# Rescheduling of the first query pair: row maxima inside the inverse-std chain, projections on banks 6 and 7, low half of w2 on GpSimd

A Trainium2 kernel in raw Bass, reviewed for correctness before it was run.

## The reference

~~~python
import numpy as np
import jax
import jax.numpy as jnp
def _softmax(x, axis=-1):
    return jax.nn.softmax(x, axis=axis)
def _gelu(x):
    return jax.nn.gelu(x, approximate=True)
def _silu(x):
    return jax.nn.silu(x)
def _sigmoid(x):
    return jax.nn.sigmoid(x)
def _layernorm(x, axis=-1, eps=1e-05):
    m = jnp.mean(x, axis=axis, keepdims=True)
    v = jnp.var(x, axis=axis, keepdims=True)
    return (x - m) / jnp.sqrt(v + eps)
def _scatter_add(tgt, idx, src, axis=0):
    return tgt.at[idx].add(src)
def _segment_sum(src, seg, n):
    return jax.ops.segment_sum(src, seg, n)
kernel_name = 'mk_xattn_seq_d1_seqx_r4_086c36'
def setup_inputs(seed: int=0):
    np.random.seed(seed)
    _w = jnp.asarray
    def _rec_inputs():
        import jax
        import jax.numpy as jnp
        _rk = jax.random.key(seed)
        x = -0.0002928 + 1 * jax.random.normal(jax.random.fold_in(_rk, 1), (8, 256, 256), jnp.float32)
        _lenS = 256 - jax.random.randint(jax.random.fold_in(_rk, 7), (8,), 0, max(1, 256 // 4) + 1, jnp.int32)
        _lenS2 = 77 - jax.random.randint(jax.random.fold_in(_rk, 8), (8,), 0, max(1, 77 // 4) + 1, jnp.int32)
        _ctx_1024P = jax.random.normal(jax.random.fold_in(_rk, 11), (8, 16, 256), jnp.float32)
        _ctx_1024c = jax.random.dirichlet(jax.random.fold_in(_rk, 511), 0.3 * jnp.ones((16,), jnp.float32), (8, 77))
        _ctx_1024t = jnp.einsum('bsk,bkd->bsd', _ctx_1024c, _ctx_1024P)
        _ctx_1024t = _ctx_1024t * jax.lax.rsqrt(jnp.mean(jnp.square(_ctx_1024t)) + 1e-12) * 0.953939
        ctx_1024 = 4.13588e-05 + 0.999923 * (_ctx_1024t + 0.3 * jax.random.normal(jax.random.fold_in(_rk, 611), (8, 77, 256), jnp.float32))
        return (x, ctx_1024)
    x, ctx_1024 = _rec_inputs()
    def _L0_xattn_setup():
        import jax, jax.numpy as jnp
        import numpy as np
        E = 256
        H = 16
        HD = E // H
        EPS = 1e-05
        def _layer_norm(x, g, b):
            mu = jnp.mean(x, axis=-1, keepdims=True)
            var = jnp.var(x, axis=-1, keepdims=True)
            return (x - mu) * jax.lax.rsqrt(var + EPS) * g + b
        key = jax.random.key(seed)
        ks = jax.random.split(key, 16)
        s = 0.02
        inp = {'query': jax.random.normal(ks[0], (4, 256, E), jnp.float32), 'key': jax.random.normal(ks[1], (4, 512, E), jnp.float32), 'value': jax.random.normal(ks[2], (4, 512, E), jnp.float32), 'wq': jax.random.normal(ks[3], (E, E), jnp.float32) * s, 'bq': jnp.zeros((E,), jnp.float32), 'wk': jax.random.normal(ks[4], (E, E), jnp.float32) * s, 'bk': jnp.zeros((E,), jnp.float32), 'wv': jax.random.normal(ks[5], (E, E), jnp.float32) * s, 'bv': jnp.zeros((E,), jnp.float32), 'wo': jax.random.normal(ks[6], (E, E), jnp.float32) * s, 'bo': jnp.zeros((E,), jnp.float32), 'ln1_g': jnp.ones((E,), jnp.float32), 'ln1_b': jnp.zeros((E,), jnp.float32), 'ln2_g': jnp.ones((E,), jnp.float32), 'ln2_b': jnp.zeros((E,), jnp.float32), 'w1': jax.random.normal(ks[7], (E, 4 * E), jnp.float32) * s, 'b1': jnp.zeros((4 * E,), jnp.float32), 'w2': jax.random.normal(ks[8], (4 * E, E), jnp.float32) * s, 'b2': jnp.zeros((E,), jnp.float32)}
        return inp
    _L0_xattn_all = _L0_xattn_setup()
    _L0_xattn_in = {k: v for k, v in _L0_xattn_all.items() if k in ('wq', 'bq', 'wk', 'bk', 'wv', 'bv', 'wo', 'bo', 'ln1_g', 'ln1_b', 'ln2_g', 'ln2_b', 'w1', 'b1', 'w2', 'b2')}
    del _L0_xattn_all
    return {'x': x, 'ctx_1024': ctx_1024, 'L0_xattn_wq': _L0_xattn_in['wq'], 'L0_xattn_bq': _L0_xattn_in['bq'], 'L0_xattn_wk': _L0_xattn_in['wk'], 'L0_xattn_bk': _L0_xattn_in['bk'], 'L0_xattn_wv': _L0_xattn_in['wv'], 'L0_xattn_bv': _L0_xattn_in['bv'], 'L0_xattn_wo': _L0_xattn_in['wo'], 'L0_xattn_bo': _L0_xattn_in['bo'], 'L0_xattn_ln1_g': _L0_xattn_in['ln1_g'], 'L0_xattn_ln1_b': _L0_xattn_in['ln1_b'], 'L0_xattn_ln2_g': _L0_xattn_in['ln2_g'], 'L0_xattn_ln2_b': _L0_xattn_in['ln2_b'], 'L0_xattn_w1': _L0_xattn_in['w1'], 'L0_xattn_b1': _L0_xattn_in['b1'], 'L0_xattn_w2': _L0_xattn_in['w2'], 'L0_xattn_b2': _L0_xattn_in['b2']}
def reference(x, ctx_1024, L0_xattn_wq, L0_xattn_bq, L0_xattn_wk, L0_xattn_bk, L0_xattn_wv, L0_xattn_bv, L0_xattn_wo, L0_xattn_bo, L0_xattn_ln1_g, L0_xattn_ln1_b, L0_xattn_ln2_g, L0_xattn_ln2_b, L0_xattn_w1, L0_xattn_b1, L0_xattn_w2, L0_xattn_b2):
    import jax
    import jax.numpy as jnp
    def _L0_xattn_ref(query, key, value, wq, bq, wk, bk, wv, bv, wo, bo, ln1_g, ln1_b, ln2_g, ln2_b, w1, b1, w2, b2):
        import jax, jax.numpy as jnp
        import numpy as np
        E = 256
        H = 16
        HD = E // H
        EPS = 1e-05
        def _layer_norm(x, g, b):
            mu = jnp.mean(x, axis=-1, keepdims=True)
            var = jnp.var(x, axis=-1, keepdims=True)
            return (x - mu) * jax.lax.rsqrt(var + EPS) * g + b
        B, Sq, _ = query.shape
        Sk = key.shape[1]
        residual = query
        qn = _layer_norm(query, ln1_g, ln1_b)
        kn = _layer_norm(key, ln1_g, ln1_b)
        vn = _layer_norm(value, ln1_g, ln1_b)
        Q = (qn @ wq + bq).reshape(B, Sq, H, HD)
        K = (kn @ wk + bk).reshape(B, Sk, H, HD)
        V = (vn @ wv + bv).reshape(B, Sk, H, HD)
        scores = jnp.einsum('bqhd,bkhd->bhqk', Q, K) / jnp.sqrt(jnp.float32(HD))
        attn = jax.nn.softmax(scores, axis=-1)
        out = jnp.einsum('bhqk,bkhd->bqhd', attn, V).reshape(B, Sq, E)
        out = out @ wo + bo
        x = residual + out
        residual2 = x
        y = _layer_norm(x, ln2_g, ln2_b)
        y = jax.nn.gelu(y @ w1 + b1, approximate=False)
        y = y @ w2 + b2
        return residual2 + y
    x = _L0_xattn_ref(x, ctx_1024, ctx_1024, L0_xattn_wq, L0_xattn_bq, L0_xattn_wk, L0_xattn_bk, L0_xattn_wv, L0_xattn_bv, L0_xattn_wo, L0_xattn_bo, L0_xattn_ln1_g, L0_xattn_ln1_b, L0_xattn_ln2_g, L0_xattn_ln2_b, L0_xattn_w1, L0_xattn_b1, L0_xattn_w2, L0_xattn_b2)
    return x
_drawn_inputs = setup_inputs
def setup_inputs(seed=0):
    import zlib
    import numpy as np
    out = dict(_drawn_inputs(seed))
    spreads = {'L0_xattn_bq': (0.0, 0.8),
     'L0_xattn_bk': (0.0, 0.8),
     'L0_xattn_bv': (0.0, 0.1),
     'L0_xattn_bo': (0.0, 0.1),
     'L0_xattn_ln1_g': (1.0, 0.6),
     'L0_xattn_ln1_b': (0.0, 0.775),
     'L0_xattn_ln2_g': (1.0, 0.6),
     'L0_xattn_ln2_b': (0.0, 0.673),
     'L0_xattn_b1': (0.0, 0.1),
     'L0_xattn_b2': (0.0, 0.1)}
    factors = {'L0_xattn_wq': 8.0, 'L0_xattn_wk': 8.0}
    for name, (base, spread) in spreads.items():
        noise = np.random.default_rng([zlib.crc32(name.encode()), seed]).standard_normal(out[name].shape)
        drawn = base * np.exp(spread * noise) if base else spread * noise
        out[name] = jnp.asarray(drawn.astype(out[name].dtype))
    for name, factor in factors.items():
        out[name] = (out[name] * factor).astype(out[name].dtype)
    return out
~~~

## The kernel before

This version passed the check below.

Parts that the change does not touch are left out, as marked.

~~~python
import concourse.bass as bass
from concourse import mybir
from contextlib import ExitStack
def xattn_block_kernel(nc, x, ctx_in, wq, wk, wv, wo, w1, w2, columns, rows, out):
    f32, f16, i32 = mybir.dt.float32, mybir.dt.float16, mybir.dt.int32
    ALU, ACT, AX = mybir.AluOpType, mybir.ActivationFunctionType, mybir.AxisListType
    NBATCH, SQ, E = x.shape
    SK = ctx_in.shape[1]
    F = w1.shape[1]
    H = 16
    HD = E // H
    P = 128
    KT = E // P
    MT = F // P
    PAIRS = NBATCH // 2
    TOK = 2 * SQ
    TT = TOK // P
    NTOK = NBATCH * SQ
    CTOK = NBATCH * SK
    CSTART = [0, 128, 256, 384, CTOK - P]
    CTT = len(CSTART)
    CCH = CTOK // 2
    SK2 = 2 * SK
    NG = H // 2
    FILLS = [(0, 1, 2), (3, 4, 5), (6, 7)]
    NF = len(FILLS) * TT
    EPS = 1e-5
    SEL = 32768.0
    RSQRT_SEED = float(0x5F3759DF)
    NEWTON = 3
    GD = 4
    REST = (PAIRS - 2) * TT
    W1_BIAS = 400
    K_BANKS = (6, 7, 4, 5)
    CONSTS = 13
# ... lines 36 to 42 left out
    with stack:
        def sb(name, shape, dt):
            return stack.enter_context(nc.sbuf_tensor(name, shape, dt))
        def sem(name):
            return stack.enter_context(nc.semaphore(name))
# ... lines 48 to 83 left out
        COL = {"q": 0, "k": 1, "v": 2, "1": 3, "o": 4, "2": 5}
# ... lines 85 to 130 left out
        bank = stack.enter_context(nc.psum_tensor("bank", [P, 8, 512], f32))
# ... lines 132 to 140 left out
        consts_ready = sem("consts_ready")
        lnb_rep_ready = sem("lnb_rep_ready")
        ln_step = {n: sem(f"ln_step_{n}") for n in ("c", "1", "rest", "2")}
        hat_ready = {n: sem(f"hat_ready_{n}") for n in ("c", "1", "2")}
        hi_ready = {n: sem(f"hi_ready_{n}") for n in ("c", "1", "2", "o")}
        rest_ready = sem("rest_ready")
        centred = sem("centred")
        lo_ready = {n: sem(f"lo_ready_{n}") for n in ("c", "1", "2", "o")}
        cT_done, cT_hi, cT_lo = sem("cT_done"), sem("cT_hi"), sem("cT_lo")
        bias_mm = {"a": sem("bias_mm_a"), "b": sem("bias_mm_b")}
        gained = {"a": sem("gained_a_ready"), "b": sem("gained_b_ready")}
        amax_ready = {"a": sem("amax_ready_a"), "b": sem("amax_ready_b")}
        amax_shared = {"a": sem("amax_shared_a"), "b": sem("amax_shared_b")}
        scale_step = {"a": sem("scale_step_a"), "b": sem("scale_step_b")}
        scales_ready = {"a": sem("scales_ready_a"), "b": sem("scales_ready_b")}
        whi_ready = {n: sem(f"whi_{n}") for n in wraw}
        wlo_ready = {n: sem(f"wlo_{n}") for n in wraw}
        k_mm, khi_ready, klo_ready = sem("k_mm"), sem("khi_ready"), sem("klo_ready")
        kpack_loaded = sem("kpack_loaded")
        v_mm, v_copied, v_ready = sem("v_mm"), sem("v_copied"), sem("v_ready")
        kcur_ready, vcur_ready = sem("kcur_ready"), sem("vcur_ready")
        xres_ready, x1res_ready = sem("xres_ready"), sem("x1res_ready")
        xT_done, xT_ready = sem("xT_done"), sem("xT_ready")
        q_done, qhi_ready, qlo_ready = sem("q_done"), sem("qhi_ready"), sem("qlo_ready")
        qpack_ready = sem("qpack_ready")
        s_done, smax_ready = sem("s_done"), sem("smax_ready")
        mhi_ready, m_ready, mT_done, mT_copied, m_rows = [sem(n) for n in (
            "mhi_ready", "m_ready", "mT_done", "mT_copied", "m_rows")]
        st_done, exp_done = sem("st_done"), sem("exp_done")
        pv_done, oT_ready = sem("pv_done"), sem("oT_ready")
        on_done, rden_ready, onat_ready = sem("on_done"), sem("rden_ready"), sem("onat_ready")
        onT_done, onT_first, onT_second = sem("onT_done"), sem("onT_first"), sem("onT_second")
        wo_done, x1_ready = sem("wo_done"), sem("x1_ready")
        yT_done, yT_first, yT_second = sem("yT_done"), sem("yT_first"), sem("yT_second")
        f1_done, gelu_done, ghi_ready, glo_ready = [sem(n) for n in ("f1_done", "gelu_done", "ghi_ready", "glo_ready")]
        f2_done, out_ready, out_stored = sem("f2_done"), sem("out_ready"), sem("out_stored")
        block = stack.enter_context(nc.Block())
# ... lines 178 to 182 left out
        def _(sp):
# ... lines 184 to 187 left out
            for n, w in (("k", wk), ("v", wv), ("q", wq)):
                sp.dma_start(wraw[n][:, :, :], w.rearrange("(c p) n -> p c n", p=P)).then_inc(ld_w[n], 16)
            sp.dma_start(x_sb[:, 0:TT, :], x_t[:, 0:TT, :]).then_inc(ld_x[0], 16)
            sp.dma_start(wraw["1"][:, :, :], w1.rearrange("(c p) n -> p c n", p=P)).then_inc(ld_w["1"], 16)
            for hh in range(2):
                for c1 in range(2):
                    src = wo.rearrange("(c k h r) n -> c h r k n", c=2, k=2, h=2)[c1, hh]
                    at = hh * 64 + c1 * 32
                    sp.dma_start(wraw["o"][at:at + 32, :, :], src).then_inc(ld_w["o"], 16)
            sp.dma_start(wraw["2"][:, :, :], w2.rearrange("(c p) n -> p c n", p=P)).then_inc(ld_w["2"], 16)
            for i in range(1, PAIRS):
                sp.dma_start(x_sb[:, i * TT:(i + 1) * TT, :], x_t[:, i * TT:(i + 1) * TT, :]).then_inc(ld_x[i], 16)
            for part, src in ((0, k_hi), (1, k_lo)):
                sp.wait_ge((khi_ready, klo_ready)[part], 2 * KT)
# ... lines 202 to 205 left out
            def pack_q(a):
                wait(sp, st_done, a * NG)
                for part, src in ((0, q_hi), (1, q_lo)):
                    sp.wait_ge((qhi_ready, qlo_ready)[part], a * KT + KT)
                    for role in ((0, 2) if part == 0 else (1,)):
                        for j in range(4):
# ... lines 212 to 227 left out
        def _(pool):
# ... lines 229 to 250 left out
            def share_magnitudes(g):
                pool.wait_ge(amax_ready[g], 6 if g == "a" else 4)
                pool.partition_all_reduce(amax_all[g][:, :], amax[g][:, :], P,
                                          bass.bass_isa.ReduceOp.max).then_inc(amax_shared[g], 1)
                pool.wait_ge(amax_shared[g], 1)
            def copy_v(a):
# ... lines 257 to 263 left out
                pool.tensor_tensor(x_res[:, :, :], x_sb[:, bass.ds(a * TT, TT), :],
                                   brow["o"][:, None, :].broadcast_to([P, TT, E]), ALU.add).then_inc(xres_ready, 1)
                pool.wait_ge(xres_ready, a + 1)
            def x1_with_bias(a):
                pool.wait_ge(x1_ready, a * TT + TT)
                wait(pool, out_stored, a * TT * 16)
                pool.tensor_tensor(x1_res[:, :, :], x1[:, :, :],
                                   brow["2"][:, None, :].broadcast_to([P, TT, E]), ALU.add).then_inc(x1res_ready, 1)
                pool.wait_ge(x1res_ready, a + 1)
            def normalise_x(a):
                pool.wait_ge(hi_ready["1"], a)
                pool.wait_ge(lo_ready["1"], a)
                pool.tensor_tensor(x_hat[:, :, :], x_sb[:, bass.ds(a * TT, TT), :],
                                   ln_buf["rest"]["mean"][:, bass.ds((a - 2) * TT, TT), None].broadcast_to([P, TT, E]),
                                   ALU.subtract).then_inc(centred, 1)
                pool.wait_ge(centred, a - 1)
                pool.tensor_tensor(x_hat[:, :, :], x_hat[:, :, :],
                                   ln_buf["rest"]["y"][:, bass.ds((a - 2) * TT, TT), None].broadcast_to([P, TT, E]),
                                   ALU.mult).then_inc(hat_ready["1"], 1)
                pool.wait_ge(hat_ready["1"], a + 1)
                pool.wait_ge(xT_done, 2 * a)
                pool.tensor_tensor(x_parts[:, 0], x_hat[:, :, :], zero[:, :, None].broadcast_to([P, TT, E]), ALU.add)\
                    .then_inc(hi_ready["1"], 1)
                pool.wait_ge(hi_ready["1"], a + 1)
                pool.tensor_tensor(x_parts[:, 1], x_hat[:, :, :], x_parts[:, 0], ALU.subtract)\
                    .then_inc(lo_ready["1"], 1)
                pool.wait_ge(lo_ready["1"], a + 1)
            share_magnitudes("a")
            share_magnitudes("b")
            for b in range(NBATCH // 2):
                pool.wait_ge(v_copied, b + 1)
                pool.tensor_tensor(v_all[:, 2 * b:2 * b + 2, :], v_all[:, 2 * b:2 * b + 2, :],
                                   bv_scaled[0:SK, None, :].broadcast_to([SK, 2, E]), ALU.add).then_inc(v_ready, 1)
                pool.wait_ge(v_ready, b + 1)
            pool.wait_ge(ld_rows, 16)
            for i in range(PAIRS):
                pool.wait_ge(ld_x[i], 16)
            copy_v(0)
            copy_v(1)
            normalise_x(2)
            x1_with_bias(0)
            copy_v(2)
            with pool.Fori(0, PAIRS - 3) as i:
                normalise_x(i + 3)
                x1_with_bias(i + 1)
                copy_v(i + 3)
            x1_with_bias(PAIRS - 2)
            x1_with_bias(PAIRS - 1)
        @block.scalar
        def _(act):
            def hi_part(n, a, src, dst):
                act.wait_ge(hat_ready[n], a + 1)
                act.activation(dst[:, 0], src[:, :, :], ACT.Copy).then_inc(hi_ready[n], 1)
            act.dma_start(cols[:, :], columns).then_inc(ld_cols, 16)
            act.dma_start(brows[:, :, :], rows.partition_broadcast(P)).then_inc(ld_rows, 16)
            act.wait_ge(pool_const, CONSTS)
            act.activation(k_cur[96:128, :, :], selector[96:128, :, None].broadcast_to([32, H, SK2]),
# ... lines 321 to 328 left out
            def weight_hi(n):
                act.activation(wp[n][:, 0], wraw[n][:, :, :], ACT.Copy, scale=scale_up[:, COL[n]:COL[n] + 1])\
                    .then_inc(whi_ready[n], 1)
            act.wait_ge(scales_ready["a"], 1)
            act.wait_ge(gained["a"], 3 * KT)
# ... lines 334 to 347 left out
            for c in range(KT):
                act.activation(wraw["1"][:, c, :], wraw["1"][:, c, :], ACT.Copy, scale=lng[2][:, c:c + 1])\
                    .then_inc(gained["b"], 1)
            def queries_hi(a, first=4):
                wait(act, qpack_ready, a * 12 * 16)
                act.wait_ge(q_done, a * KT + 1)
                act.activation(q_hi[:, 0, :], bank[:, first, :], ACT.Identity, bias=bscaled["q"][:, 0:1])\
                    .then_inc(qhi_ready, 1)
            def exps(a, s0, s1):
                for s in range(s0, s1):
                    act.wait_ge(st_done, a * NG + s + 1)
                    b0 = 2 * (s % 2)
                    act.activation(probs[:, 2 * s:2 * s + 2, :], bank[0:SK, b0:b0 + 2, :], ACT.Exp,
                                   scale=sc_exp[0:SK, :]).then_inc(exp_done, 1)
            def back(a):
                for t in range(TT):
                    act.wait_ge(onat_ready, TT * a + t + 1)
                    act.activation(o_parts[:, 0, t, :], o_nat[:, t, :], ACT.Copy).then_inc(hi_ready["o"], 1)
                act.wait_ge(onT_done, 2 * a + 1)
                act.activation(onT[:, :, :, 0:SQ], transposed(0), ACT.Copy).then_inc(onT_first, 1)
            def split_y(a):
                for t in range(TT):
                    act.wait_ge(hat_ready["2"], TT * a + t + 1)
                    act.activation(y_parts[:, 0, t, :], y_hat[:, t, :], ACT.Copy).then_inc(hi_ready["2"], 1)
            def copy_yT(f):
                act.wait_ge(yT_done, 2 * f + 1)
                act.activation(yT[:, :, :, 0:SQ], transposed(0), ACT.Copy).then_inc(yT_first, 1)
            def gelus(f, m0, m1):
                for m in range(m0, m1):
                    act.wait_ge(f1_done, f * MT + m + 1)
                    if m >= GD:
                        act.wait_ge(glo_ready, f * MT + m - GD + 1)
                    act.activation(g_full[:, m % GD, :], bank[:, 6 + m % 2, :], ACT.Gelu,
                                   bias=bfull["1"][:, m:m + 1], scale=scale_dn[:, 3:4]).then_inc(gelu_done, 1)
                    act.wait_ge(gelu_done, f * MT + m + 1)
                    act.activation(g_hi[:, m, :], g_full[:, m % GD, :], ACT.Copy, scale=scale_up[:, 3:4])\
                        .then_inc(ghi_ready, 1)
            def pair(a, mlp=True, nxt=True):
                if mlp:
                    gelus(a - 1, 0, MT)
                first = 2 if mlp else 5
                exps(a, 0, first)
                if nxt:
                    queries_hi(a + 1)
                exps(a, first, NG)
                back(a)
                split_y(a)
                copy_yT(a)
            queries_hi(0, first=2)
            for b in range(NBATCH // 2):
                act.wait_ge(v_mm, b + 1)
                act.activation(v_all[:, 2 * b:2 * b + 2, :], bank[0:SK, 4 + b, :].rearrange("p (b n) -> p b n", b=2),
                               ACT.Copy).then_inc(v_copied, 1)
            act.wait_ge(scales_ready["b"], 1)
            for n in ("o", "1", "2"):
                weight_hi(n)
            hi_part("1", 1, x_hat, x_parts)
            pair(0, mlp=False)
            with act.Fori(0, PAIRS - 2) as i:
                pair(i + 1)
            pair(PAIRS - 1, nxt=False)
            gelus(PAIRS - 1, 0, MT)
        @block.vector
        def _(dve):
            def row_stats(n, t, src):
                dve.bn_stats(ln_buf[n]["st"][:, t, :], src).then_inc(ln_step[n], 1)
            def inv_std(n, a, tiles, between=None):
                b = ln_buf[n]
                steps = tiles + 10 + 3 * NEWTON
# ... lines 417 to 428 left out
                mean_e, mean_o = b["st"][:, :, 1], b["st"][:, :, 4]
                dve.tensor_tensor(vec("b"), mean_e, mean_o, ALU.subtract).then_inc(ln_step[n], 1)
                dve.tensor_tensor(vec("c"), b["st"][:, :, 2], b["st"][:, :, 5], ALU.add).then_inc(ln_step[n], 1)
                dve.tensor_tensor(vec("a"), mean_e, mean_o, ALU.add).then_inc(ln_step[n], 1)
                results(3)
                dve.tensor_tensor(vec("h"), vec("b"), vec("b"), ALU.mult).then_inc(ln_step[n], 1)
                dve.tensor_scalar(vec("y"), vec("c"), 1.0 / E, EPS, ALU.mult, ALU.add).then_inc(ln_step[n], 1)
                dve.tensor_scalar(vec("mean"), vec("a"), 0.5, None, ALU.mult).then_inc(ln_step[n], 1)
                results(1)
                dve.scalar_tensor_tensor(vec("v"), vec("h"), 0.25, vec("y"), ALU.mult, ALU.add)\
                    .then_inc(ln_step[n], 1)
                results(2)
                dve.tensor_scalar(vec("h").bitcast(i32), vec("v").bitcast(i32), 1, None,
                                  ALU.logical_shift_right).then_inc(ln_step[n], 1)
                dve.tensor_scalar(vec("c"), vec("v"), -0.5, None, ALU.mult).then_inc(ln_step[n], 1)
                results(1)
                dve.tensor_scalar(vec("y").bitcast(i32), vec("h").bitcast(i32), -1.0, RSQRT_SEED,
                                  ALU.mult, ALU.add).then_inc(ln_step[n], 1)
                for _ in range(NEWTON):
                    results(1)
                    dve.tensor_tensor(vec("a"), vec("y"), vec("y"), ALU.mult).then_inc(ln_step[n], 1)
                    results(1)
                    dve.tensor_tensor(vec("b"), vec("a"), vec("c"), ALU.mult).then_inc(ln_step[n], 1)
                    results(1)
                    dve.scalar_tensor_tensor(vec("y"), vec("b"), 1.5, vec("y"), ALU.add, ALU.mult)\
# ... lines 454 to 464 left out
            def lo_part(n, a, src, dst):
                dve.wait_ge(hi_ready[n], a + 1)
                dve.tensor_tensor(dst[:, 1], src[:, :, :], dst[:, 0], ALU.subtract).then_inc(lo_ready[n], 1)
            def gain(n, products):
# ... lines 469 to 549 left out
            def keys_lo(kk):
                h, c = kk // 2, kk % 2
                dve.wait_ge(khi_ready, kk + 1)
                dve.scalar_tensor_tensor(k_lo[:, h, c * CCH:(c + 1) * CCH], bank[:, K_BANKS[kk], 0:CCH],
                                         bscaled["k"][:, h:h + 1], k_hi[:, h, c * CCH:(c + 1) * CCH],
                                         ALU.add, ALU.subtract).then_inc(klo_ready, 1)
            keys_lo(0)
            lo_part("1", 0, x_hat, x_parts)
            weight_lo("q", wraw["q"][:, :, :])
            keys_lo(1)
            keys_lo(2)
            def copy_xT(a, first=4):
                for half in range(2):
                    dve.wait_ge(xT_done, 2 * a + half + 1)
                    dve.tensor_copy(xT[:, :, :, half * SQ:(half + 1) * SQ], transposed(half, first))\
                        .then_inc(xT_ready, 1)
            def queries_hi(a, first=4):
                dve.wait_ge(q_done, a * KT + 2)
                dve.tensor_scalar(q_hi[:, 1, :], bank[:, first + 1, :], bscaled["q"][:, 1:2], None, ALU.add)\
                    .then_inc(qhi_ready, 1)
            def queries_lo(a, h, first=4):
                dve.wait_ge(qhi_ready, a * KT + h + 1)
                dve.scalar_tensor_tensor(q_lo[:, h, :], bank[:, first + h, :], bscaled["q"][:, h:h + 1],
                                         q_hi[:, h, :], ALU.add, ALU.subtract).then_inc(qlo_ready, 1)
            def maxima(a, *fills):
                for fill in fills:
                    t, groups = fill // len(FILLS), FILLS[fill % len(FILLS)]
                    dve.wait_ge(s_done, a * NF + fill + 1)
                    s0, s1 = 2 * groups[0], 2 * groups[-1] + 2
                    dve.tensor_reduce(smax[:, t, s0:s1],
                                      bank[:, fill % 4, 0:(s1 - s0) * SK].rearrange("p (h k) -> p h k", k=SK),
                                      AX.X, ALU.max).then_inc(smax_ready, 1)
            def max_scaled(a):
                dve.wait_ge(smax_ready, (a + 1) * NF)
                dve.tensor_scalar(m_parts[:, :, 0, :], smax[:, :, :], -1.0 / SEL, None, ALU.mult)\
                    .then_inc(mhi_ready, 1)
                dve.wait_ge(mhi_ready, a + 1)
                dve.scalar_tensor_tensor(m_parts[:, :, 1, :], smax[:, :, :], -1.0 / SEL, m_parts[:, :, 0, :],
                                         ALU.mult, ALU.subtract).then_inc(m_ready, 1)
            def max_rows(a):
                dve.wait_ge(mT_done, a + 1)
                dve.tensor_copy(mT[96:128, :], half16(4)[0:32, 0:TOK]).then_inc(mT_copied, 1)
                dve.wait_ge(mT_copied, a + 1)
                for g0, g1 in ((0, 2), (2, NG)):
                    dve.tensor_copy(qpack[96:128, g0:g1, :], mT[96:128, None, :].broadcast_to([32, g1 - g0, TOK]))\
                        .then_inc(m_rows, 1)
            def copy_o(a, g):
                dve.wait_ge(pv_done, 4 * a + g + 1)
                dve.tensor_copy(oT[:, g, :], bank[:, 4 + g % 2, :]).then_inc(oT_ready, 1)
            def normalise_o(a, t):
                dve.wait_ge(on_done, TT * a + t + 1)
                o_ps = bank[:, t, :].rearrange("p (s d) -> p s d", d=32)
                dve.reciprocal(rden[:, t, :], o_ps[:, :, HD]).then_inc(rden_ready, 1)
                dve.wait_ge(rden_ready, TT * a + t + 1)
                dve.tensor_tensor(o_nat[:, t, :].rearrange("p (s d) -> p s d", d=HD), o_ps[:, :, 0:HD],
                                  rden[:, t, :, None].broadcast_to([P, H, HD]), ALU.mult).then_inc(onat_ready, 1)
            def o_lo(a, t):
                dve.wait_ge(hi_ready["o"], TT * a + t + 1)
                dve.tensor_tensor(o_parts[:, 1, t, :], o_nat[:, t, :], o_parts[:, 0, t, :], ALU.subtract)\
                    .then_inc(lo_ready["o"], 1)
            def back(a, masking, waiting=None, between=None):
                copy_o(a, 0)
                if masking:
                    mask_k(a + 1)
                for g in range(1, 4):
                    copy_o(a, g)
                for t in range(TT):
                    normalise_o(a, t)
                    if t:
                        o_lo(a, t - 1)
                o_lo(a, TT - 1)
                if waiting:
                    waiting()
                dve.wait_ge(onT_done, 2 * a + 2)
                dve.tensor_copy(onT[:, :, :, SQ:2 * SQ], transposed(1)).then_inc(onT_second, 1)
                dve.wait_ge(xres_ready, a + 1)
                wait(dve, x1res_ready, a)
                def x1_stats(t):
                    dve.wait_ge(x1_ready, TT * a + t + 1)
                    row_stats("2", t, x1[:, t, :])
                for t in range(TT):
                    dve.wait_ge(wo_done, TT * a + t + 1)
                    dve.scalar_tensor_tensor(x1[:, t, :], bank[:, t, 0:E], sc_vo[:, :], x_res[:, t, :],
                                             ALU.mult, ALU.add).then_inc(x1_ready, 1)
                    if t:
                        x1_stats(t - 1)
                x1_stats(TT - 1)
                inv_std("2", a, TT, between)
                wait(dve, hi_ready["2"], TT * a)
                for t in range(TT):
                    normalised("2", t, x1[:, t, :], y_hat).then_inc(hat_ready["2"], 1)
# ... lines 641 to 643 left out
            def y_lo(a, t):
                dve.wait_ge(hi_ready["2"], TT * a + t + 1)
                dve.tensor_tensor(y_parts[:, 1, t, :], y_hat[:, t, :], y_parts[:, 0, t, :], ALU.subtract)\
                    .then_inc(lo_ready["2"], 1)
            def copy_yT(f):
                dve.wait_ge(yT_done, 2 * f + 2)
                dve.tensor_copy(yT[:, :, :, SQ:2 * SQ], transposed(1)).then_inc(yT_second, 1)
            def gelu_lo(f, m):
                dve.wait_ge(ghi_ready, f * MT + m + 1)
                dve.scalar_tensor_tensor(g_lo[:, m, :], g_full[:, m % GD, :], scale_up[:, 3:4], g_hi[:, m, :],
                                         ALU.mult, ALU.subtract).then_inc(glo_ready, 1)
            def outputs(f, t, first=6):
                if t == 0:
                    dve.wait_ge(x1res_ready, f + 1)
                dve.wait_ge(f2_done, f * TT + t + 1)
                dve.scalar_tensor_tensor(x1_res[:, t, :], bank[:, first + (t % 2 if first else t), 0:E], sc_12[:, :], x1_res[:, t, :],
                                         ALU.mult, ALU.add).then_inc(out_ready, 1)
            def mask_k(a):
                wait(dve, st_done, a * NG)
                for u in range(2):
                    dve.tensor_scalar(k_cur[0:96, u:H:2, :], kpack[:, :, bass.ds(a * SK2, SK2)],
                                      evenodd[0:96, u:u + 1], None, ALU.mult).then_inc(kcur_ready, 1)
            copy_xT(0, first=0)
            keys_lo(3)
# ... lines 668 to 673 left out
            dve.wait_ge(ld_w["o"], 64)
            magnitude(1, "b", wraw["o"][:, :, :], AX.XY)
            queries_lo(0, 0, first=2)
            queries_hi(0, first=2)
            queries_lo(0, 1, first=2)
            dve.wait_ge(gained["b"], KT)
            magnitude(0, "b", wraw["1"][:, :, :], AX.XY)
            dve.wait_ge(ld_w["2"], 16)
            magnitude(2, "b", wraw["2"][:, :, :], AX.XY)
            dve.wait_ge(ld_x[1], 16)
            for t in range(TT):
                row_stats("1", t, x_sb[:, TT + t, :])
            dve.wait_ge(kpack_loaded, 12 * 16)
            mask_k(0)
            scales("b", 3, 6, None)
            dve.tensor_tensor(sc_vo[:, :], scale_dn[:, 2:3], scale_dn[:, 4:5], ALU.mult)
            dve.tensor_tensor(sc_12[:, :], scale_dn[:, 3:4], scale_dn[:, 5:6], ALU.mult)\
                .then_inc(scales_ready["b"], 1)
            inv_std("1", 1, TT)
            all_normalised("1", lambda t: x_sb[:, TT + t, :], TT, x_hat)
            maxima(0, *range(NF))
            max_scaled(0)
            max_rows(0)
            dve.wait_ge(scales_ready["b"], 1)
            lo_part("1", 1, x_hat, x_parts)
            weight_lo("o", wraw["o"][:, :, :])
            for i in range(2, PAIRS):
                dve.wait_ge(ld_x[i], 16)
            for t in range(REST):
                row_stats("rest", t, x_sb[:, 2 * TT + t, :])
            copy_xT(1)
            inv_std("rest", 0, REST, {14: lambda: queries_lo(1, 0)})
            dve.tensor_copy(ln_buf["rest"]["h"][:, :], ln_buf["rest"]["y"][:, :]).then_inc(rest_ready, 1)
            queries_hi(1)
            queries_lo(1, 1)
            weight_lo("1", wraw["1"][:, :, :])
            weight_lo("2", wraw["2"][:, :, :])
            back(0, True)
            copy_yT(0)
            def pair(a, nxt=True):
                f = a - 1
                maxima(a, *range(7))
                gelu_lo(f, 0)
                maxima(a, 7, 8)
                gelu_lo(f, 1)
                maxima(a, 9, 10)
                gelu_lo(f, 2)
                maxima(a, 11)
                max_scaled(a)
                gelu_lo(f, 3)
                max_rows(a)
                gelu_lo(f, 4)
                gelu_lo(f, 5)
                if nxt:
                    copy_xT(a + 1)
                gelu_lo(f, 6)
                gelu_lo(f, 7)
                if nxt:
                    queries_lo(a + 1, 0)
                    queries_hi(a + 1)
                    queries_lo(a + 1, 1)
                outputs(f, 0)
                back(a, nxt, lambda: outputs(f, 1), {9: lambda: outputs(f, 2)})
                copy_yT(a)
                outputs(f, 3)
            with dve.Fori(0, PAIRS - 2) as i:
                pair(i + 1)
            pair(PAIRS - 1, nxt=False)
            for m in range(MT):
                gelu_lo(PAIRS - 1, m)
            for t in range(TT):
                outputs(PAIRS - 1, t, first=0)
        @block.tensor
        def _(pe):
            def split_product(dst, lhs, rhs, tiles):
                terms = [(c, a, b) for c in range(tiles) for a, b in ((0, 0), (0, 1), (1, 0))]
                for n, (c, a, b) in enumerate(terms):
                    mm = pe.matmul(dst, lhs(a, c), rhs(b, c), start=(n == 0), stop=(n == len(terms) - 1))
                return mm
            pe.wait_ge(lnb_rep_ready, 1)
            for n in ("k", "v", "q"):
# ... lines 755 to 775 left out
            pe.wait_ge(pool_const, 4)
            pe.wait_ge(hi_ready["c"], 1)
            pe.wait_ge(lo_ready["c"], 1)
            for t in range(CTT):
                if t >= 4:
# ... lines 781 to 786 left out
                tr.then_inc(cT_done, 1)
            w1_bias(6, MT).then_inc(bias_mm["b"], 1)
            pe.wait_ge(cT_lo, CTT)
            def transpose_parts(parts, hi, lo, a, tiles, done, first=4):
                for t in range(TT):
# ... lines 792 to 800 left out
                    if t % 2:
                        tr.then_inc(done, 1)
            def queries(a, first=4):
                pe.wait_ge(xT_ready, 2 * a + 2)
                for h in range(KT):
                    split_product(bank[:, first + h, :], lambda part, k: wp["q"][:, part, k, h * P:(h + 1) * P],
                                  lambda part, k: xT[:, part, k, :], KT).then_inc(q_done, 1)
            pe.wait_ge(wlo_ready["k"], 1)
            pe.wait_ge(consts_ready, 6)
            for h in range(KT):
# ... lines 811 to 848 left out
            def scores_t(a, s):
# ... lines 850 to 860 left out
                mm.then_inc(st_done, 1)
            def values(a, g):
                if g == 0:
                    pe.wait_ge(vcur_ready, a + 1)
# ... lines 865 to 883 left out
            def output_projection(a):
                pe.wait_ge(wlo_ready["o"], 1)
                for t in range(TT):
                    if t % 2 == 0:
                        pe.wait_ge((onT_first, onT_second)[t // 2], a + 1)
                    split_product(bank[:, t, 0:E], lambda part, k: onT[:, part, k, t * P:(t + 1) * P],
                                  lambda part, k: wp["o"][:, part, k, :], KT).then_inc(wo_done, 1)
            def transpose_y(a):
                transpose_parts(y_parts, hi_ready["2"], lo_ready["2"], a, TT, yT_done)
            def hidden(f, m):
# ... lines 894 to 896 left out
                if m >= 2:
                    pe.wait_ge(gelu_done, f * MT + m - 1)
                split_product(bank[:, 6 + m % 2, :], lambda part, k: wp["1"][:, part, k, m * P:(m + 1) * P],
                              lambda part, k: yT[:, part, k, :], KT).then_inc(f1_done, 1)
            def mlp_out(f, t, k0=0, k1=MT, first=6):
                if t == 0 and k0 == 0 and first:
                    pe.wait_ge(gelu_done, f * MT + MT)
                    pe.wait_ge(glo_ready, f * MT + MT)
                if t >= 2 and k0 == 0 and first:
                    pe.wait_ge(out_ready, f * TT + t - 1)
# ... lines 907 to 914 left out
            def pair(a, mlp=True, nxt=True):
                f = a - 1
                if mlp:
                    hidden(f, 0)
                    pe.wait_ge(smax_ready, a * NF + 1)
                scores(a, 4, 5, 6)
                if mlp:
                    hidden(f, 1)
                scores(a, 7, 8, 9)
                if mlp:
                    hidden(f, 2)
                scores(a, 10, 11)
                if mlp:
                    hidden(f, 3)
                    hidden(f, 4)
                    hidden(f, 5)
                else:
                    pe.wait_ge(v_copied, NBATCH // 2)
                max_transposed(a)
                if mlp:
                    hidden(f, 6)
                    hidden(f, 7)
                else:
                    for s in range(4):
                        scores_t(a, s)
                if nxt:
                    pe.wait_ge(mT_copied, a + 1)
                    transpose_parts(x_parts, hi_ready["1"], lo_ready["1"], a + 1, 1, xT_done)
                if mlp:
                    scores_t(a, 0)
                    scores_t(a, 1)
                else:
                    scores_t(a, 4)
                    scores_t(a, 5)
                if nxt:
                    queries(a + 1)
                if mlp:
                    scores_t(a, 2)
                    mlp_out(f, 0, 0, 2)
                    scores_t(a, 3)
                    mlp_out(f, 0, 2, 5)
                    scores_t(a, 4)
                    mlp_out(f, 0, 5, MT)
                    scores_t(a, 5)
                if not mlp:
                    scores_t(a, 6)
                    scores_t(a, 7)
                if nxt:
                    pe.wait_ge(qlo_ready, KT * a + 2 * KT)
                values(a, 0)
                if mlp:
                    scores_t(a, 6)
                    scores_t(a, 7)
                for g in range(1, 4):
                    values(a, g)
                rows_of_outputs(a)
                if mlp:
                    mlp_out(f, 1)
                transpose_parts(o_parts, hi_ready["o"], lo_ready["o"], a, TT, onT_done)
                output_projection(a)
                if mlp:
                    mlp_out(f, 2)
                    mlp_out(f, 3, 0, 5)
                if nxt:
                    scores(a + 1, 0, 1, 2, 3)
                transpose_y(a)
                if mlp:
                    mlp_out(f, 3, 5, MT)
            scores(0, 0, 1, 2, 3)
            pair(0, mlp=False)
            pe.wait_ge(wlo_ready["1"], 1)
            pe.wait_ge(wlo_ready["2"], 1)
            with pe.Fori(0, PAIRS - 2) as i:
                pair(i + 1)
# ... lines 989 to 993 left out
            for m in range(MT):
                if m + 2 < MT:
                    hidden(f, m + 2)
                pe.wait_ge(ghi_ready, f * MT + m + 1)
                pe.wait_ge(glo_ready, f * MT + m + 1)
                for t in range(TT):
                    mlp_out(f, t, m, m + 1, first=0)
_ORDER = ["x", "ctx_1024"] + ["L0_xattn_" + n for n in ("wq", "wk", "wv", "wo", "w1", "w2")]
_COLUMNS = ["L0_xattn_" + n for n in ("ln1_g", "ln1_b", "ln2_g", "ln2_b", "bq", "bk", "b1")]
_ROWS = ["L0_xattn_" + n for n in ("bv", "bo", "b2")]
def kernel(**inputs):
# ... lines 1005 to 1012 left out
    for name, a in laid.items():
        arrays[f"in_{name}"] = a
        args.append(nc.dram_tensor(f"in_{name}", a.shape, mybir.dt.from_np(a.dtype), kind="ExternalInput").ap())
    out = nc.dram_tensor("out", arrays["in_x"].shape, mybir.dt.float32, kind="ExternalOutput").ap()
# ... lines 1017 to 1020 left out
~~~

## The change

The change shortens the first, unpipelined pair of the attention block. VectorE runs the pair-0 row maxima in the gaps of an inverse-standard-deviation chain, and pair 1's transposes and query projection move to PSUM banks 6 and 7, so `values` on banks 4 and 5 no longer waits for them. The low half of the second MLP weight moves from VectorE to GpSimd, and the `copy_o` calls leave `back` so that VectorE can interleave them with other setup work. The steady-state loop should keep its old order.

~~~diff
--- before.py
+++ after.py
@@ -155,8 +155,9 @@
         scales_ready = {"a": sem("scales_ready_a"), "b": sem("scales_ready_b")}
         whi_ready = {n: sem(f"whi_{n}") for n in wraw}
         wlo_ready = {n: sem(f"wlo_{n}") for n in wraw}
         k_mm, khi_ready, klo_ready = sem("k_mm"), sem("khi_ready"), sem("klo_ready")
+        w2_scaled = sem("w2_scaled")
         kpack_loaded = sem("kpack_loaded")
         v_mm, v_copied, v_ready = sem("v_mm"), sem("v_copied"), sem("v_ready")
         kcur_ready, vcur_ready = sem("kcur_ready"), sem("vcur_ready")
         xres_ready, x1res_ready = sem("xres_ready"), sem("x1res_ready")
@@ -298,8 +299,14 @@
             pool.wait_ge(ld_rows, 16)
             for i in range(PAIRS):
                 pool.wait_ge(ld_x[i], 16)
             copy_v(0)
+            pool.wait_ge(whi_ready["2"], 1)
+            pool.tensor_tensor(wraw["2"][:, :, :], wraw["2"][:, :, :],
+                               scale_up[:, 5:6, None].broadcast_to([P, MT, E]), ALU.mult).then_inc(w2_scaled, 1)
+            pool.wait_ge(w2_scaled, 1)
+            pool.tensor_tensor(wp["2"][:, 1], wraw["2"][:, :, :], wp["2"][:, 0], ALU.subtract)\
+                .then_inc(wlo_ready["2"], 1)
             copy_v(1)
             normalise_x(2)
             x1_with_bias(0)
             copy_v(2)
@@ -387,9 +394,9 @@
                     gelus(a - 1, 0, MT)
                 first = 2 if mlp else 5
                 exps(a, 0, first)
                 if nxt:
-                    queries_hi(a + 1)
+                    queries_hi(a + 1, 4 if mlp else 6)
                 exps(a, first, NG)
                 back(a)
                 split_y(a)
                 copy_yT(a)
@@ -606,14 +613,9 @@
             def o_lo(a, t):
                 dve.wait_ge(hi_ready["o"], TT * a + t + 1)
                 dve.tensor_tensor(o_parts[:, 1, t, :], o_nat[:, t, :], o_parts[:, 0, t, :], ALU.subtract)\
                     .then_inc(lo_ready["o"], 1)
-            def back(a, masking, waiting=None, between=None):
-                copy_o(a, 0)
-                if masking:
-                    mask_k(a + 1)
-                for g in range(1, 4):
-                    copy_o(a, g)
+            def back(a, waiting=None, between=None):
                 for t in range(TT):
                     normalise_o(a, t)
                     if t:
                         o_lo(a, t - 1)
@@ -688,28 +690,34 @@
             scales("b", 3, 6, None)
             dve.tensor_tensor(sc_vo[:, :], scale_dn[:, 2:3], scale_dn[:, 4:5], ALU.mult)
             dve.tensor_tensor(sc_12[:, :], scale_dn[:, 3:4], scale_dn[:, 5:6], ALU.mult)\
                 .then_inc(scales_ready["b"], 1)
-            inv_std("1", 1, TT)
+            inv_std("1", 1, TT, {k: (lambda n=n: maxima(0, n)) for n, k in enumerate((0, 3, 6, 7, 9, 10, 11, 12, 14, 16, 18, 19))})
+            max_scaled(0)
             all_normalised("1", lambda t: x_sb[:, TT + t, :], TT, x_hat)
-            maxima(0, *range(NF))
-            max_scaled(0)
             max_rows(0)
             dve.wait_ge(scales_ready["b"], 1)
+            weight_lo("o", wraw["o"][:, :, :])
             lo_part("1", 1, x_hat, x_parts)
-            weight_lo("o", wraw["o"][:, :, :])
             for i in range(2, PAIRS):
                 dve.wait_ge(ld_x[i], 16)
-            for t in range(REST):
+            for t in range(REST // 2):
                 row_stats("rest", t, x_sb[:, 2 * TT + t, :])
-            copy_xT(1)
-            inv_std("rest", 0, REST, {14: lambda: queries_lo(1, 0)})
+            copy_xT(1, first=6)
+            copy_o(0, 0)
+            queries_lo(1, 0, first=6)
+            queries_hi(1, first=6)
+            queries_lo(1, 1, first=6)
+            copy_o(0, 1)
+            mask_k(1)
+            weight_lo("1", wraw["1"][:, :, :])
+            copy_o(0, 2)
+            for t in range(REST // 2, REST):
+                row_stats("rest", t, x_sb[:, 2 * TT + t, :])
+            copy_o(0, 3)
+            inv_std("rest", 0, REST)
             dve.tensor_copy(ln_buf["rest"]["h"][:, :], ln_buf["rest"]["y"][:, :]).then_inc(rest_ready, 1)
-            queries_hi(1)
-            queries_lo(1, 1)
-            weight_lo("1", wraw["1"][:, :, :])
-            weight_lo("2", wraw["2"][:, :, :])
-            back(0, True)
+            back(0)
             copy_yT(0)
             def pair(a, nxt=True):
                 f = a - 1
                 maxima(a, *range(7))
@@ -732,9 +740,14 @@
                     queries_lo(a + 1, 0)
                     queries_hi(a + 1)
                     queries_lo(a + 1, 1)
                 outputs(f, 0)
-                back(a, nxt, lambda: outputs(f, 1), {9: lambda: outputs(f, 2)})
+                copy_o(a, 0)
+                if nxt:
+                    mask_k(a + 1)
+                for g in range(1, 4):
+                    copy_o(a, g)
+                back(a, lambda: outputs(f, 1), {9: lambda: outputs(f, 2)})
                 copy_yT(a)
                 outputs(f, 3)
             with dve.Fori(0, PAIRS - 2) as i:
                 pair(i + 1)
@@ -933,41 +946,42 @@
                 max_transposed(a)
                 if mlp:
                     hidden(f, 6)
                     hidden(f, 7)
-                else:
-                    for s in range(4):
-                        scores_t(a, s)
-                if nxt:
-                    pe.wait_ge(mT_copied, a + 1)
-                    transpose_parts(x_parts, hi_ready["1"], lo_ready["1"], a + 1, 1, xT_done)
-                if mlp:
+                    if nxt:
+                        pe.wait_ge(mT_copied, a + 1)
+                        transpose_parts(x_parts, hi_ready["1"], lo_ready["1"], a + 1, 1, xT_done)
                     scores_t(a, 0)
                     scores_t(a, 1)
-                else:
-                    scores_t(a, 4)
-                    scores_t(a, 5)
-                if nxt:
-                    queries(a + 1)
-                if mlp:
+                    if nxt:
+                        queries(a + 1)
                     scores_t(a, 2)
                     mlp_out(f, 0, 0, 2)
                     scores_t(a, 3)
                     mlp_out(f, 0, 2, 5)
                     scores_t(a, 4)
                     mlp_out(f, 0, 5, MT)
                     scores_t(a, 5)
-                if not mlp:
+                    if nxt:
+                        pe.wait_ge(qlo_ready, KT * a + 2 * KT)
+                    values(a, 0)
                     scores_t(a, 6)
                     scores_t(a, 7)
-                if nxt:
-                    pe.wait_ge(qlo_ready, KT * a + 2 * KT)
-                values(a, 0)
-                if mlp:
+                    for g in range(1, 4):
+                        values(a, g)
+                else:
+                    for s in range(4):
+                        scores_t(a, s)
+                    transpose_parts(x_parts, hi_ready["1"], lo_ready["1"], a + 1, 1, xT_done, first=6)
+                    values(a, 0)
+                    scores_t(a, 4)
+                    scores_t(a, 5)
+                    queries(a + 1, first=6)
+                    values(a, 1)
                     scores_t(a, 6)
                     scores_t(a, 7)
-                for g in range(1, 4):
-                    values(a, g)
+                    values(a, 2)
+                    values(a, 3)
                 rows_of_outputs(a)
                 if mlp:
                     mlp_out(f, 1)
                 transpose_parts(o_parts, hi_ready["o"], lo_ready["o"], a, TT, onT_done)
~~~

## The check

The check is the build for the chip, then a run in the instruction-level simulator with its race detector on. The run must end, and the outputs must be finite and agree with the reference within bounds. The ways it can end:

A. it passes
B. a data race: two accesses to the same memory (SBUF, PSUM or DRAM) that nothing orders, a PSUM bank conflict among them
C. a semaphore race: a wait that different increments can meet, or an increment or clear that is not ordered with a wait and can change what the wait sees
D. deadlock or hang: instructions wait on each other for ever, whether the build finds the cycle, the simulator stops, or the run times out
E. NaN or inf turns up in an output or on the way
F. wrong values: finite, but they differ from the reference by more than the check allows
G. a read of memory that was never written or still holds another tile's data, or an access out of bounds
H. the build refuses the kernel: no space, an operand or instruction that the hardware rules do not allow, or a check of the builder such as low-precision accumulation
I. the chip stops the program with an error

## The review, before the run

Constants: KT=2, TT=4, NG=8, NF=12, REST=8, PAIRS=4.

**Banks 6 and 7 in pair 0.** Their previous contents are V. PE passes `pe.wait_ge(v_copied, NBATCH // 2)` before `max_transposed`, so ACT has read all four V banks. The transposes write 6 and 7, and `copy_xT(1, first=6)` reads them. `queries(1, first=6)` overwrites them only after `xT_ready` reaches 4. ACT reads bank 6 (`4 if mlp else 6`) and DVE `queries_hi` reads bank 7. `queries_lo(1, 0)` reads bank 6 after `qhi_ready` 3, which only ACT can supply at that point. All four users agree on 6.

**Next writer of bank 6.** This is `hidden(0, 0)` in pair 1, and pair 0 no longer waits for `qlo_ready`. SP's `pack_q(1)` waits for `qhi_ready` and `qlo_ready` at 4. `scores(1, 0, 1, 2, 3)` must wait for that packed data, and PE issues it before `hidden`. The order is transitive.

**Banks 4 and 5.** The dropped `mT_copied` wait protected bank 4. `values(0, 0)` now writes there after `scores_t(0..3)`, which consume `qpack[96:128]` and so need `m_rows`. DVE raises `m_rows` only after waiting for `mT_copied`. Bank 5 last held V. `values(0, 2)` and `values(0, 3)` reuse the banks after `copy_o(0, 0)` and `copy_o(0, 1)`.

**Deadlock trace of pair 0.**
- PE runs scores_t 0–3, transposes, values 0, scores_t 4–5, queries, values 1, scores_t 6–7, values 2–3.
- ACT runs exps 0–4, `queries_hi(1, 6)`, exps 5–7.
- scores_t 6 needs exp 4, which precedes ACT's query wait. scores_t 7 needs exp 5, which follows `q_done` 3, already issued by PE.
- DVE runs copy_xT, copy_o 0, the query splits, copy_o 1, `mask_k(1)`, copy_o 2.
- `mask_k(1)` needs `st_done` 8. PE reaches that before values 2, so no cycle forms.

**`inv_std` hooks.** The argument of `results` reads as the number of operations that follow. The hook positions are then 0, 3, 6, 7, 9, 10, 11 and onward to 19. The twelve keys (0, 3, 6, 7, 9, 10, 11, 12, 14, 16, 18, 19) all lie in that set, and the older keys 9 and 14 fit it too. Key 19 needs a final `results` call, which is in omitted text. The `tensor_copy` of `y` straight after `inv_std("rest", ...)` had no other wait, so a closing wait must exist there. If that wait is not a `results` call, `maxima(0, 11)` is lost. This place deserves the least trust. `n=n` binds each lambda correctly.

**`rest_ready`.** It now comes after `copy_o(0, 0..3)`. If the hidden body of `copy_v(0)` waited for it, `vcur_ready` would deadlock. Its data is first used in `normalise_x(2)`, after `copy_v(1)`, so such a wait in `copy_v(0)` is unlikely.

**w2 on GpSimd.** The in-place scale of `wraw["2"]` follows `whi_ready["2"]`, so ACT has read it. DVE's `magnitude` read is ordered through `amax_ready["b"]`. `scale_up` is ordered through `scales_ready["b"]` and ACT. Column 5 matches `COL["2"]`. The second operation waits for `w2_scaled`, which the skill page "GPSIMD Engine Reference" calls for where cores share data. Both operands are in SBUF. PE waits for `wlo_ready["2"]` before its loop, and the single increment now comes from Pool. An fp32 product followed by a subtraction leaves the numerics as intended.

**Other checks.**
- `x_parts[:, 1]` is still written after pair 0's transposes, and PE waits for `hi_ready` and `lo_ready`.
- `row_stats` still makes eight `rest` increments, 4 + 4.
- `xres_ready` 1 precedes Pool's new work, so `back(0)` is not held up by it.
- The `mlp` branches of PE, ACT and DVE keep their former order, and both `back` calls match the new signature.
- One more semaphore fits.

Chances: A 86%, B 4%, C 1%, D 6%, E 0.5%, F 1%, G 0.5%, H 0.5%, I 0.5%.

Forecast: A.

## The result

The version passed the check.

## Which parts matter

Each of these was run through the same check:

- the change without its part at lines 302 to 302 (from `copy_v(1)`) of the kernel before: deadlocked ("DeadlockException: Deadlock detected! / simulate(): machine quiescent with 9 timeline(s) still parked — deadlock: /   core 0 I-1131: parked on SemWait { wait: SyncWait { sync_type: semaphore, id: 179, ant_name: Some("s_done"), wait_mode: sem_ge_reg, wait_value: None, wait_reg: Some("DVE_tmp_1128") }, receive_overhead_ns: 7 }")
- the change without its part at lines 937 to 969 (from `else:`) of the kernel before: read memory that it had not written, or went out of bounds ("RuntimeError: Attempt to read data for psum tensor bank (id: 1) accessed memory that's partially uninitialized")

## Why

Two of the new couplings are decided by runs. The rest is supported by reading the printed lines, and by the fact that the full version ended with correct values.

**The producer of `wlo_ready["2"]`.** The change removes `weight_lo("2", wraw["2"][:, :, :])` from VectorE and puts two GpSimd operations before `copy_v(1)`. The second of them carries `.then_inc(wlo_ready["2"], 1)`.

The run without that part deadlocked, with an instruction parked on `s_done` through a VectorE register. In code order, PE finishes `pair(0, mlp=False)`, whose last two calls are `scores(a + 1, 0, 1, 2, 3)` and `transpose_y(a)`. It then meets `pe.wait_ge(wlo_ready["2"], 1)`, and only after that enters its loop. By count, `s_done` can reach 12 + 4 = 16.

VectorE does not wait for the weight. Its first loop trip has a = 1, and `maxima(a, *range(7))` needs 17 for fill 4. So VectorE waits for PE, and PE waits for an increment that no engine issues. The message gives no wait value, so the figure 17 is a count from the code.

**The bank number shared by PE, VectorE and ScalarE.** In pair 0, PE now writes `first=6`. VectorE reads with `copy_xT(1, first=6)` and the query splits, and ScalarE with `queries_hi(a + 1, 4 if mlp else 6)`.

With PE's old branch kept, the run failed on a read of PSUM that was "partially uninitialized". The old branch transposes into banks 4 and 5. `xT_done` still rises, so `copy_xT(1, first=6)` is released onto banks that PE has not filled. It is the first reader, because `queries` waits for the `xT_ready` that it raises.

By the reads printed, the V projection fills partitions 0:77 of those banks and the keys columns 0:308, which fits "partially"; the matmuls that write them are in omitted lines. The message names neither the bank index nor the instruction.

**Banks 4 and 5.** The waits on `mT_copied` and `qlo_ready` are gone from PE's pair-0 branch. Queries no longer occupy these banks, so the `qlo_ready` wait has nothing left to guard there.

Bank 4 still holds the transposed maxima. `max_rows` copies it out before it raises `m_rows`, and `values(a, 0)` stands after `scores_t` 0 to 3. That `scores_t` waits for `m_rows` is in omitted lines. The race detector raised nothing in the full run.

**The twelve maxima.** `max_scaled(0)` waits for `smax_ready` at 12. Only `maxima` raises it, and the full run ended. So every hook passed to `inv_std("1", 1, TT, ...)` fired, key 19 included. One key that matched no hook position would have left 11 of the 12 `maxima` calls made (not run).

**The w2 operands.** GpSimd scales `wraw["2"]` in place only after `pool.wait_ge(whi_ready["2"], 1)`, which ScalarE raises once it has read the raw weight. Without that wait, ScalarE could read a weight that had already been scaled (not run).

**Order inside pair 0.** `mask_k(1)` waits for `st_done` 8 and stands before `copy_o(0, 2)`. PE issues `scores_t(a, 7)` before `values(a, 2)`, so no cycle forms. With `mask_k(1)` before `copy_o(0, 0)`, a cycle would depend on the bank waits inside `values`, which are omitted (not run).

The runs do not settle which wait orders the reuse of bank 6 by `hidden(0, 0)`. The chain through `pack_q(1)` passes through omitted lines. They do not show a time gain either.

## On a chip

No chip run is shown. The Trainium skill's "PSUM — Partial Sum Buffer" says that two engines in one bank and quadrant at once raise an error and can corrupt data, so the moved traffic on banks 4 to 7 still depends on every completion order holding under real timing. Whether the new schedule is faster is shown by nothing here.

## The review in hindsight

The forecast was right. Two steps carried it. The first was matching the bank across engines: "All four users agree on 6." The run with PE's old branch shows that this agreement is needed. The second was finding the new producer: "PE waits for `wlo_ready["2"]` before its loop, and the single increment now comes from Pool." The run without the Pool operations deadlocks.

The review marked the `inv_std` hooks as least trusted and derived from the `tensor_copy` of `y` that a closing wait must exist. It left open whether that wait is a `results` call. The finished run answers this, since `smax_ready` had to reach 12.

One remark is loose. The `w2_scaled` wait was tied to cores that share data, but both Pool operations are elementwise over the same partitions. Each core therefore rereads only its own partitions, and the cross-core case on that page does not apply. That does not show that the wait can be dropped, and no run tried it.

## What to carry to other kernels

When work moves from one engine to another, find every wait on its semaphore and confirm that the increments it counts are still raised, no more and no fewer, by work that does not itself depend on the waiter; the symptom may appear on a different semaphore and engine. When a buffer index becomes a parameter such as `first`, list every writer and reader on every engine and compare the value each passes for that trip, because a semaphore count can release a reader onto the wrong bank. When operations move into optional hooks keyed by position, check that every key matches a position that is reached, and that the total the next wait expects counts every hook.
